# A change to a kernel

A Trainium2 kernel in raw Bass. Each change is traced through the code before it is run; then its result is given, and at the end why.

## The inputs

From the reference program:

~~~python
kernel_name = 'mk_flamingo_gated_d2_seqx_r4_70f2af'
~~~

The reference program's inputs, by name, type and shape:

~~~text
x: float32 [4, 512, 256]
ctx_1024: float32 [4, 64, 256]
mask_1x1xSxS2_ik0: int32 [1, 1, 512, 64]
g_xattn: float32 [2]
g_ffn: float32 [2]
L0_xattn_Wq: float32 [256, 256]
L0_xattn_Wk: float32 [256, 256]
L0_xattn_Wv: float32 [256, 256]
L0_xattn_Wo: float32 [256, 256]
L0_ffn_Wr: float32 [256, 8]
L0_ffn_br: float32 [8]
L0_ffn_W1: float32 [8, 256, 1024]
L0_ffn_b1: float32 [8, 1024]
L0_ffn_W2: float32 [8, 1024, 512]
L0_ffn_b2: float32 [8, 512]
L0_ffn_W3: float32 [8, 512, 256]
L0_ffn_b3: float32 [8, 256]
L1_xattn_Wq_w: float32 [256, 256]
L1_xattn_Wq_b: float32 [256]
L1_xattn_Wk_w: float32 [256, 256]
L1_xattn_Wk_b: float32 [256]
L1_xattn_Wv_w: float32 [256, 256]
L1_xattn_Wv_b: float32 [256]
L1_xattn_Wo_w: float32 [256, 256]
L1_xattn_Wo_b: float32 [256]
L1_ffn_gate_w: float32 [2, 256]
L1_ffn_w1: float32 [2, 256, 1024]
L1_ffn_b1: float32 [2, 1024]
L1_ffn_w2: float32 [2, 1024, 256]
L1_ffn_b2: float32 [2, 256]
L1_ffn_sw1: float32 [256, 1024]
L1_ffn_sb1: float32 [1024]
L1_ffn_sw2: float32 [1024, 256]
L1_ffn_sb2: float32 [256]
~~~

## The kernel

This version passes the check below. Parts that the changes do not touch are left out, as marked.

~~~python
import numpy as np
from contextlib import ExitStack
import concourse.bass as bass
from concourse import mybir
F32 = mybir.dt.float32
F32R = mybir.dt.float32r
BF16 = mybir.dt.bfloat16
I32 = mybir.dt.int32
ALU = mybir.AluOpType
ACT = mybir.ActivationFunctionType
AX = mybir.AxisListType
B, S, D = 4, 512, 256
# ... lines 13 to 15 left out
P = 128
T = B * S
# ... lines 18 to 22 left out
E0, F1, F2 = 8, 1024, 512
E1, FH = 2, 1024
M1, M2, MH = F1 // P, F2 // P, FH // P
SLOT = 256
HALVES = SLOT // P
SLOTS0 = T // SLOT + E0 - 1
# ... lines 29 to 34 left out
BITS = 4
HIDDEN_BANKS = (2, 3, 6, 7)
DRAIN_UNITS = 3
def f32(ap):
    return ap.bitcast(F32)
# ... lines 40 to 88 left out
def sigmoid_attention(nc, k, io):
    QUADS = PAIRS // C
    NORMS = [(0, 0), (1, 0), (2, 0), (3, 0), (0, 1), (1, 1), (2, 1), (3, 1)]
    NTH = {n: i for i, n in enumerate(NORMS)}
# ... lines 93 to 95 left out
    ctx = ExitStack()
    with ctx:
        def sb(name, shape, dt=F32):
            return ctx.enter_context(nc.sbuf_tensor(f"a_{name}", shape, dt))
        def sem(name):
            k["spent"].append(nc.alloc_semaphore(name=f"a_{name}"))
            return k["spent"][-1]
# ... lines 103 to 132 left out
        bn_ok, mv_ok, rs_ok, ln_step = sem("bn_ok"), sem("mv_ok"), sem("rs_ok"), sem("ln_step")
        n1_ok, t1_done, th1_ok, tl1_ok = (sem(n) for n in ("n1_ok", "t1_done", "th1_ok", "tl1_ok"))
# ... lines 135 to 137 left out
        y_done, y_used, lg_done, lg_ok = (sem(n) for n in ("y_done", "y_used", "lg_done", "lg_ok"))
# ... lines 139 to 173 left out
        def _(pool):
# ... lines 175 to 216 left out
            for q in range(1, LAST):
                b, kind = NORMS[q]
# ... lines 219 to 235 left out
        def _(act):
# ... lines 237 to 239 left out
            def q_hi(b):
                act.wait_ge(q_done, b + 1)
                if b >= 2:
                    act.wait_ge(s_done, PAIRS * (b - 1))
                nc.scalar.activation(qT_hi[:, b % 2], ps[:, 2:4, :], ACT.Copy).then_inc(qh_ok, 1)
# ... lines 245 to 285 left out
            def spread(j):
                for a in range(2):
                    r = slice(2 * HD * j, 2 * HD * (j + 1))
                    nc.scalar.activation(kz_hi[r, :, :, j, a, :].rearrange("p c b n -> p (c b) n"),
                                         kT[r].rearrange("p c b n -> p (c b) n"), ACT.Copy, scale=odd[r, a:a + 1]).then_inc(kzh_ok, 1)
# ... lines 291 to 320 left out
        def _(dve):
            def statistics(b, kind):
                q = NTH[b, kind]
                if kind == 0:
                    for i in range(TB):
                        last = nc.vector.bn_stats(ln_st[:, i, :], k["x"][:, b * TB + i, :])
                    last.then_inc(bn_ok, 1)
                dve.wait_ge(bn_ok, 3 * q + 1)
                for i in range(TB):
                    last = nc.vector.bn_aggr(ln_mv[:, q, i, :], ln_st[:, i, :])
                last.then_inc(bn_ok, 1)
                dve.wait_ge(bn_ok, 3 * q + 2)
                nc.vector.tensor_scalar(ln_var[:], ln_mv[:, q, :, 1], EPS, None, ALU.add).then_inc(bn_ok, 1)
                dve.wait_ge(bn_ok, 3 * q + 3)
                nc.vector.tensor_scalar(ln_rstd[:, q].bitcast(I32), ln_var[:].bitcast(I32), -0.5, float(RSQRT_SEED),
                                        ALU.mult, ALU.add).then_inc(mv_ok, 1)
                dve.wait_ge(mv_ok, q + 1)
                if kind or not b:
                    normalise_on_vector(nc, dve, ln_mv[:, q], ln_var[:], last_tmp[:], ln_rstd[:, q], ln_shift[:, q], last_step,
                                        b + kind).then_inc(rs_ok, 1)
            def norm_1(b):
                dve.wait_ge(x_ld[b], 16)
                statistics(b, 0)
# ... lines 344 to 448 left out
        def _(pe):
            def input_T(b):
                if b:
                    pe.wait_ge(n1_ok, b)
                    pe.wait_ge(tl1_ok, b)
                else:
                    pe.wait_ge(n0_ok, 2)
                if b >= 3:
                    pe.wait_ge(th2_ok, b - 2)
                for c in range(C):
                    for i in range(TB):
                        last = nc.tensor.transpose(ps[:, c, i * P:(i + 1) * P], xq[:, i, c * P:(c + 1) * P], k["ident"][:])
                last.then_inc(t1_done, 1)
# ... lines 462 to 493 left out
                        last = nc.tensor.transpose(ps[:, c, i * P:(i + 1) * P], k["xn"][:, b * TB + i, c * P:(c + 1) * P], k["ident"][:])
# ... lines 495 to 551 left out
            for s in range(B + 1):
# ... lines 553 to 563 left out
                if 2 <= s < B:
                    pe.wait_ge(tl1_ok, min(s + 2, B))
# ... lines 566 to 582 left out
def softmax_attention(nc, k, io):
    NORMS = [(0, 0), (1, 0), (2, 0), (3, 0), (0, 1), (1, 1), (2, 1), (3, 1)]
    NTH = {n: i for i, n in enumerate(NORMS)}
# ... lines 586 to 592 left out
    ctx = ExitStack()
    with ctx:
        def sb(name, shape, dt=F32):
            return ctx.enter_context(nc.sbuf_tensor(f"s_{name}", shape, dt))
        def sem(name):
            return ctx.enter_context(nc.semaphore(f"s_{name}"))
# ... lines 599 to 621 left out
        bn_ok, mv_ok, rs_ok, ln_step = sem("bn_ok"), sem("mv_ok"), sem("rs_ok"), sem("ln_step")
        n1_ok, t1_done, th1_ok, tl1_ok = (sem(n) for n in ("n1_ok", "t1_done", "th1_ok", "tl1_ok"))
# ... lines 624 to 628 left out
        y_done, y_used, lg_done, lg_ok = (sem(n) for n in ("y_done", "y_used", "lg_done", "lg_ok"))
        fb_ld, f1_ld, f2_ld = sem("fb_ld"), [sem(f"f1_ld{h}") for h in range(2)], [sem(f"f2_ld{h}") for h in range(2)]
        f1h_ok, f1l_ok, f2h_ok, f2l_ok = (sem(n) for n in ("f1h_ok", "f1l_ok", "f2h_ok", "f2l_ok"))
        u_hb, u_relu, u_hh, u_hl, u_y, u_used = (sem(n) for n in ("u_hb", "u_relu", "u_hh", "u_hl", "u_y", "u_used"))
        WQ, WO = range(2)
        ps = k["ps"]
        kb_ld, ctxh_ok, ctxl_ok, kwh_ok, kwl_ok, kp_done, kT_ok, kzh_ok, kzl_ok, vp_done, vz_ok = (
# ... lines 636 to 641 stand in the diff
        plain = pT[:].rearrange("p j n -> p (j n)")
        kT, kT_hi = (plain[:, a * B * C * KEYS:(a + 1) * B * C * KEYS] for a in range(2))
        kT_lo = oT_lo[:, 0, :]
# ... lines 645 to 652 left out
        block = ctx.enter_context(nc.Block(no_gpsimd_drain=True))
        @block.sync
        def _(sp):
            sp.dma_start(bk[:], io["bk"]).then_inc(kb_ld, 16)
            sp.dma_start(bv[:], io["bv"]).then_inc(kb_ld, 16)
            sp.wait_ge(bo0, 1)
            sp.dma_start(bo[0:1, :], io["bo"]).then_inc(c_ld, 16)
            sp.dma_start(mask_i[:], io["mask"]).then_inc(c_ld, 16)
            sp.dma_start(rw[:], io["rw"][1]).then_inc(c_ld, 16)
            sp.dma_start(bq[:], io["bq"]).then_inc(fb_ld, 16)
            sp.dma_start(k["fb1"][:], io["fb1"]).then_inc(fb_ld, 16)
# ... lines 664 to 670 left out
        def _(pool):
            def gather(b):
                for t in range(b * TB, (b + 1) * TB):
                    pool.indirect_dma_start(out=k["xn"][:, t, :], out_offset=None, in_=k["ys0"],
                                            in_offset=bass.IndirectOffsetOnAxis(ap=k["back0"][:, t:t + 1], axis=0)).then_inc(yg_ok[b], 16)
            def spread(b):
                for c in range(C):
                    last = nc.gpsimd.tensor_tensor(kz_lo[:, b, c].rearrange("p (h n) -> p h n", n=KEYS),
                                                   by_head(f32(kT_lo))[:, b * C + c:b * C + c + 1, :].to_broadcast([P, HPC, KEYS]),
# ... lines 680 to 692 stand in the diff
                if n < NT:
                    pool.wait_ge(mx_ok, n + 1)
                    nc.gpsimd.tensor_tensor(sc[:, n % 3], sc[:, n % 3], top[:, n % 2, :, None].to_broadcast([P, HEADS, KEYS]),
                                            ALU.subtract).then_inc(sub_ok, 1)
# ... lines 697 to 700 left out
                if 1 <= n < B:
                    spread(n)
                if n in W1_AT:
                    h = W1_AT.index(n)
                    pool.wait_ge(f1h_ok, h + 1)
                    nc.gpsimd.tensor_tensor(sw1_lo(h), f32(sw1_lo(h)), f32(sw1_hi(h)), ALU.subtract).then_inc(f1l_ok, 1)
            for h in range(2):
                pool.wait_ge(f2h_ok, h + 1)
                nc.gpsimd.tensor_tensor(sw2_lo(h), f32(sw2_lo(h)), f32(sw2_hi(h)), ALU.subtract).then_inc(f2l_ok, 1)
        @block.scalar
        def _(act):
            def norm(b, kind, out, done):
                q = NTH[b, kind]
                act.wait_ge(rs_ok, q + 1)
# ... lines 715 to 718 left out
            def norm_1(b):
                if b:
                    act.wait_ge(t1_done, b)
                norm(b, 0, xq, n1_ok)
            def transposed_hi(b, done, ok):
                act.wait_ge(done, b + 1)
                nc.scalar.activation(k["xT_hi"][:, :, b * S:(b + 1) * S], ps[:, 0:2, :], ACT.Copy).then_inc(ok, 1)
            def q_hi(b):
                act.wait_ge(q_done, b + 1)
                if b >= 2:
                    act.wait_ge(s_done, TB * (b - 1))
                for m in range(C):
                    last = nc.scalar.activation(qT_hi[:, b % 2, m], ps[:, 2 + m, :], ACT.Identity, bias=bq[:, m:m + 1])
                last.then_inc(qh_ok, 1)
# ... lines 733 to 754 left out
            act.wait_ge(kTh_ok, 1)
            for h in range(HPC):
                nc.scalar.activation(of_head(kz_hi, h), by_head(kT_hi), ACT.Copy, scale=k["head_rows"][:, h:h + 1]).then_inc(kzh_ok, 1)
# ... lines 758 to 769 stand in the diff
                    q_hi(b + 1)
                if r == 3 and 0 <= b - 1 < B:
# ... lines 772 to 787 left out
                if r == 1 and b + 2 < B:
                    norm_1(b + 2)
                if r == 2 and 0 <= b - 2 < B:
                    norm(b - 2, 1, k["xn"][:, (b - 2) * TB:(b - 1) * TB, :], n2_ok)
                if r == 3 and b + 2 < B:
                    transposed_hi(b + 2, t1_done, th1_ok)
# ... lines 794 to 797 left out
                        nc.scalar.activation(sw2_hi(h), f32(sw2_lo(h)), ACT.Copy).then_inc(f2h_ok, 1)
                if n in FIRST:
# ... lines 800 to 806 stand in the diff
                last.then_inc(bn_ok, 1)
                dve.wait_ge(bn_ok, 3 * q + 1)
# ... lines 809 to 814 stand in the diff
                nc.vector.tensor_scalar(ln_rstd[:, q].bitcast(I32), ln_var[:].bitcast(I32), -0.5, float(RSQRT_SEED),
                                        ALU.mult, ALU.add).then_inc(mv_ok, 1)
# ... lines 817 to 823 stand in the diff
                                               in1=xb, op0=ALU.mult, op1=ALU.add).then_inc(xa_ok, 1)
                if b == 0:
# ... lines 826 to 832 stand in the diff
                                        f32(k["xT_hi"][:, :, b * S:(b + 1) * S]), ALU.subtract).then_inc(tl, 1)
            def q_lo(b):
                dve.wait_ge(qh_ok, b + 1)
                for m in range(C):
                    last = nc.vector.scalar_tensor_tensor(out=qT_lo[:, b % 2, m], in0=ps[:, 2 + m, :], scalar=bq[:, m:m + 1],
                                                          in1=f32(qT_hi[:, b % 2, m]), op0=ALU.add, op1=ALU.subtract)
# ... lines 839 to 857 left out
            def residual(b):
                dve.wait_ge(y_done, b + 1)
                xb = k["x"][:, b * TB:(b + 1) * TB, :]
                nc.vector.scalar_tensor_tensor(out=xb, in0=ps[:, 0:2, :].rearrange("p a (t d) -> p (a t) d", d=D), scalar=k["tg"][:, 1:2],
                                               in1=xb, op0=ALU.mult, op1=ALU.add).then_inc(y_used, 1)
                dve.wait_ge(y_used, b + 1)
# ... lines 864 to 867 left out
            def hidden(u):
                if u:
                    dve.wait_ge(u_y, HALVES * u)
                for m in range(MH):
# ... lines 872 to 875 left out
                    nc.vector.tensor_tensor(uh_lo[:, m], u32[:, m % TB, :], f32(uh_hi[:, m]), ALU.subtract).then_inc(u_hl, 1)
            def add_shared(u):
                for t in range(HALVES):
                    dve.wait_ge(u_y, HALVES * u + t + 1)
                    x_tile = k["x"][:, u * HALVES + t, :]
# ... lines 881 to 883 left out
            nc.vector.tensor_tensor(ctx_lo.rearrange("p c b t n -> p (c b) t n"),
                                    k["ctx_raw"][:].rearrange("p c b n -> p (c b) n")[:, :, None, :].to_broadcast([P, C * B, 2, KEYS]),
                                    f32(ctx_hi.rearrange("p c b t n -> p (c b) t n")), ALU.subtract).then_inc(ctxl_ok, 1)
            for w in range(2):
                dve.wait_ge(kwh_ok, w + 1)
                nc.vector.tensor_tensor(kw_lo[:, w], w_raw[:, w], f32(kw_hi[:, w]), ALU.subtract).then_inc(kwl_ok, 1)
            for w in range(2):
                dve.wait_ge(wh_ok, w + 1)
                nc.vector.tensor_tensor(w_lo[:, w], w_raw[:, 2 + w], f32(w_hi[:, w]), ALU.subtract).then_inc(wl_ok, 1)
# ... lines 893 to 897 left out
            nc.vector.tensor_tensor(rw_lo[:], rw[:], f32(rw_hi[:]), ALU.subtract).then_inc(cst_ok, 1)
            nc.vector.tensor_tensor(bo_lo[:], bo[:], f32(bo_hi[:]), ALU.subtract).then_inc(cst_ok, 1)
            nc.vector.tensor_copy(ones_r[:].rearrange("p (a n) -> p a n", a=2), cap[:, 0:1, :].to_broadcast([P, 2, KEYS])).then_inc(cst_ok, 1)
            dve.wait_ge(cst_ok, 6)
# ... lines 902 to 910 stand in the diff
                src = value_rows(b).rearrange("p (j a d) -> p j a d", a=2, d=HD)
                for a in range(2):
                    r = slice(a * KEYS, (a + 1) * KEYS)
# ... lines 914 to 920 stand in the diff
            dve.wait_ge(cap_ok, 2)
            for n in range(TICKS):
                b, r = divmod(n, TB)
                if n < NT:
# ... lines 925 to 938 stand in the diff
                    if b + 2 < B:
                        transposed_lo(b + 2, th1_ok, tl1_ok)
                    if 0 <= b - 1 < B:
                        dve.wait_ge(oh_ok, b)
                        nc.vector.tensor_tensor(oT_lo[:], ps[:, 2:4, :], f32(oT_hi[:]), ALU.subtract).then_inc(ol_ok, 1)
# ... lines 944 to 950 left out
        def _(pe):
            def input_T(b):
                pe.wait_ge(n1_ok, b + 1)
                if b:
                    pe.wait_ge(tl1_ok, b)
                for c in range(C):
                    for i in range(TB):
                        last = nc.tensor.transpose(ps[:, c, i * P:(i + 1) * P], xq[:, i, c * P:(c + 1) * P], k["ident"][:])
                last.then_inc(t1_done, 1)
            def q_proj(b):
                pe.wait_ge(tl1_ok, b + 1)
# ... lines 962 to 1017 left out
                        last = nc.tensor.transpose(ps[:, c, i * P:(i + 1) * P], k["xn"][:, b * TB + i, c * P:(c + 1) * P], k["ident"][:])
# ... lines 1019 to 1042 left out
            def second_layer(u):
                pe.wait_ge(f2l_ok, 2)
                for t in range(HALVES):
                    if u:
                        pe.wait_ge(u_used, HALVES * (u - 1) + t + 1)
# ... lines 1048 to 1059 left out
            for m in range(C):
                for c in range(C):
                    w = slice(m * P, (m + 1) * P)
# ... lines 1063 to 1075 stand in the diff
            pe.wait_ge(cst_ok, 6)
            pe.wait_ge(kzh_ok, HPC)
            scores(0)
            for n in range(TICKS):
# ... lines 1080 to 1091 left out
                if r == 0:
                    if b + 1 < B:
                        q_proj(b + 1)
                    if 0 <= b - 2 < B:
                        pe.wait_ge(tl1_ok, min(b + 2, B))
# ... lines 1097 to 1099 left out
                if r == 1 and 0 <= b - 3 < B:
                    if b == 3:
                        pe.wait_ge(y_used, b - 1)
                    logits(b - 3)
                if r == 2 and b + 2 < B:
                    if b >= 2:
                        pe.wait_ge(y_used, b - 1)
# ... lines 1107 to 1109 left out
                if r == 3 and 0 <= b - 2 < B:
                    pe.wait_ge(tl1_ok, min(b + 3, B))
                    pe.wait_ge(y_used, b - 1)
# ... lines 1113 to 1123 left out
def routing_steps(nc, k, L, sb, sem):
    E = E1 if L else E0
# ... lines 1126 to 1139 left out
    over = sb("over", [P, E, T // SLOT])
    slots = sb("slots", [P, E])
# ... lines 1142 to 1148 left out
        sem(n) for n in ("r_chain", "consts", "oh_ok", "pre_ok", "pos_ok", "scat", "meta_ok"))
# ... lines 1150 to 1152 left out
    def on_pool(pool, meanwhile):
# ... lines 1154 to 1166 left out
        for t in range(NT):
            pool.indirect_dma_start(out=xs, out_offset=bass.IndirectOffsetOnAxis(ap=pos[:, t:t + 1], axis=0),
                                    in_=k["xn"][:, t, :], in_offset=None).then_inc(scat, 16)
# ... lines 1170 to 1174 left out
    def on_dve(dve, between=lambda step: None):
# ... lines 1176 to 1187 left out
        if L:
            link(nc.vector.tensor_reduce(top[:], lg[:], AX.X, ALU.max))
            nc.vector.tensor_tensor(eq[:], lg[:], top[:, :, None].to_broadcast([P, NT, E]), ALU.subtract).then_inc(exp_step, 1)
# ... lines 1191 to 1214 left out
        link(nc.vector.tensor_tensor(tot, tot, slots[:, :, None].to_broadcast([P, E, NT]), ALU.add))
# ... lines 1216 to 1226 left out
def slots_of(nc, eng, meta, e, most):
    word = eng.value_load(meta[0:1, bass.ds(e, 1)], min_val=0, max_val=(((E0 << BITS) + most) << BITS) + most)
    why = "the table is built with these bounds"
    n0 = nc.s_assert_within(eng.snap(word & ((1 << BITS) - 1)), 0, most - 1, skip_runtime_bounds_check_because=why)
    n1 = nc.s_assert_within(eng.snap((word >> BITS) & ((1 << BITS) - 1)), 0, most, skip_runtime_bounds_check_because=why)
    v = nc.s_assert_within(eng.snap(word >> 2 * BITS), 0, E0, skip_runtime_bounds_check_because=why)
    return n0, n1, v
def experts_phase(nc, k, io):
    BL = M1 + M2
    ctx = ExitStack()
    with ctx:
        def sb(name, shape, dt=F32):
            return ctx.enter_context(nc.sbuf_tensor(f"e_{name}", shape, dt))
        def sem(name):
            return ctx.enter_context(nc.semaphore(f"e_{name}"))
        w1_raw, w2_raw, w3_raw = sb("w1_raw", [P, M1, C, P]), sb("w2_raw", [P, M2, M1, P]), sb("w3_raw", [P, M2, D])
        w1_hi, w2_hi, w3_hi = sb("w1_hi", [P, M1, C, P], F32R), sb("w2_hi", [P, M2, M1, P], F32R), sb("w3_hi", [P, M2, D], F32R)
        w1_lo, w2_lo, w3_lo = sb("w1_lo", [P, M1, C, P], F32R), sb("w2_lo", [P, M2, M1, P], F32R), sb("w3_lo", [P, M2, D], F32R)
# ... lines 1245 to 1265 stand in the diff
        ps, meta, xs, ys = k["ps"], k["meta0"], k["xs0"], k["ys0"]
        vz = k["vz"]
        LAST, UNITS = B - 1, T // SLOT
# ... lines 1269 to 1271 left out
        step, over = sb("r_step", [P, UNITS]), sb("r_over", [P, E0, UNITS])
        slots, some, ends, seen, ones, word = (sb(n, [P, w]) for n, w in (
            ("r_slots", E0), ("r_some", E0), ("r_ends", E0 + 1), ("r_prior", E0 + 1), ("r_ones", E0), ("r_word", E0)))
        spare, count = sb("r_spare", [P, E0]), sb("r_count", [P, SLOTS0 + 1])
        past, rowf = sb("r_past", [P, SLOTS0 + 1, E0]), sb("r_rowf", [P, SLOTS0 + 1])
        rows = sb("r_rows", [1, SLOTS0 + 1], I32)
        skip, visit, visit_ok = sb("r_skip", [P, SLOTS0 + 1, E0]), sb("r_visit", [1, SLOTS0 + 1], I32), sem("visit_ok")
        bounds, posy = sb("r_bounds", [P, E0]), sb("r_posy", [P, NT])
        after, gone = sb("r_after", [P, NT, E0]), sb("r_gone", [P, NT])
        consts, r_link, r_oh_ok, r_ranked, r_pos_ok, meta_ok, rows_ok = (
            sem(n) for n in ("consts", "r_link", "r_oh_ok", "r_ranked", "r_pos_ok", "meta_ok", "rows_ok"))
        CONSTS = UNITS + SLOTS0 + 1 + E0 + 4
# ... lines 1284 to 1296 stand in the diff
                        cols = slice(h * M2 // 2, (h + 1) * M2 // 2)
                        sp.dma_start(w2_raw[:, cols], io["W2"][bass.ds(e * P, P), cols]).then_inc(w2_ld[h], 16)
                    sp.wait_ge(w3l_ok, v + 1)
                    sp.dma_start(w3_raw[:], io["W3"][bass.ds(e * P, P)]).then_inc(w3_ld, 16)
                sp.end_ifs()
# ... lines 1302 to 1307 stand in the diff
            sp.wait_ge(fw_st, 16 * 2 * (E1 + 1))
        @block.gpsimd
        def _(pool):
            def bucket_of(s):
                block = pool.value_load(rows[0:1, bass.ds(s, 1)], min_val=0, max_val=E0 * UNITS)
                return xs[bass.ds(block * SLOT, SLOT), :].rearrange("(t p) d -> p t d", p=P)
            def result_of(s):
                return ys[bass.ds((s + 1) * SLOT, SLOT), :].rearrange("(t p) d -> p t d", p=P)
            def slot(s, e=None):
                pool.wait_ge(gt_done, s + 1)
                pool.dma_start(xg[:], bucket_of(s + 1)).then_inc(xg_ld, 16)
# ... lines 1319 to 1325 stand in the diff
            nc.gpsimd.memset(ends[:, 0:1], 0.0).then_inc(consts, 1)
            nc.gpsimd.memset(seen[:, 0:1], 0.0).then_inc(consts, 1)
            nc.gpsimd.memset(meta[:], 0).then_inc(consts, 1)
            for e in range(E0):
                nc.gpsimd.memset(bounds[:, e:e + 1], float((e + 1) * T)).then_inc(consts, 1)
            for j in range(SLOTS0 + 1):
                nc.gpsimd.memset(count[:, j:j + 1], float(j)).then_inc(consts, 1)
            pool.wait_ge(r_pos_ok, 1)
            for t in range(LAST * TB, NT):
                pool.indirect_dma_start(out=xs, out_offset=bass.IndirectOffsetOnAxis(ap=k["pos0"][:, t:t + 1], axis=0),
# ... lines 1336 to 1348 stand in the diff
                with pool.If(n0 < n1):
                    slot(n0, e)
                    with pool.If(n0 + 1 < n1):
                        with pool.Fori(n0 + 1, n1) as s:
                            slot(s)
# ... lines 1354 to 1361 stand in the diff
                for m in range(BL):
                    act.wait_ge(hb_done, s * BL + m + 2)
                    act.wait_ge(hl_ok, s * BL + m + 1)
                    nc.scalar.activation(h32[:, m % RING], ps[:, HIDDEN_BANKS[m % RING], 0:SLOT], ACT.Gelu,
                                         bias=be[:, m:m + 1]).then_inc(gelu_ok, 1)
                    if v is not None and m in W2_AT:
                        i = W2_AT.index(m)
                        if i % 2 == 0:
                            act.wait_ge(w2_ld[i // 2], 16 * v + 16)
                        nc.scalar.activation(w2_hi[:, i], w2_raw[:, i], ACT.Copy).then_inc(w2h_ok, 1)
                    if v is not None and m == W3_AT:
                        act.wait_ge(w3_ld, 16 * v + 16)
                        act.wait_ge(y_done, (s + 1) * HALVES + 1)
                        nc.scalar.activation(w3_hi[:], w3_raw[:], ACT.Copy).then_inc(w3h_ok, 1)
                    if m == M1 - 1:
# ... lines 1377 to 1380 left out
            act.sem_inc(gelu_ok, RING)
# ... lines 1382 to 1384 left out
            def first_weights(v):
                act.wait_ge(w1_ld, 16 * v + 16)
# ... lines 1387 to 1389 left out
            act.wait_ge(zero_ok, 1)
            first_weights(0)
            transposed(0)
            act.wait_ge(meta_ok, 3)
            with act.Fori(0, E0) as e:
# ... lines 1395 to 1401 stand in the diff
                            slot(s)
                    act.end_ifs()
# ... lines 1404 to 1406 left out
        def _(dve):
            def transposed(s):
                dve.wait_ge(gh_ok, s + 1)
                nc.vector.tensor_tensor(gT_lo[:], ps[:, 0, :].rearrange("p (c n) -> p c n", c=C), f32(gT_hi[:]),
# ... lines 1411 to 1417 stand in the diff
            def slot(s, v, first):
                for m in range(BL):
                    n = s * BL + m
                    dve.wait_ge(gelu_ok, n + 1 + RING)
                    nc.vector.tensor_copy(h_hi[:, m], h32[:, m % RING]).then_inc(hh_ok, 1)
                    dve.wait_ge(hh_ok, n + 1)
# ... lines 1424 to 1439 stand in the diff
                nonlocal links
                links += 1
                ins.then_inc(r_link, 1)
# ... lines 1443 to 1451 left out
            link(nc.vector.tensor_reduce(slots[:], over[:], AX.X, ALU.add))
            link(nc.vector.tensor_scalar(some[:], slots[:], 0.0, None, ALU.is_gt))
            link(nc.vector.tensor_tensor_scan(ends[:, 1:E0 + 1], ones[:], slots[:], 0.0, ALU.mult, ALU.add))
# ... lines 1455 to 1462 left out
            link(nc.vector.tensor_scalar(spare[:], slots[:], -1.0, float(UNITS), ALU.mult, ALU.add))
            link(nc.vector.tensor_tensor(past[:], count[:, :, None].to_broadcast([P, SLOTS0 + 1, E0]),
                                         ends[:, None, 1:E0 + 1].to_broadcast([P, SLOTS0 + 1, E0]), ALU.is_ge))
            link(nc.vector.tensor_tensor(skip[:], past[:], spare[:, None, :].to_broadcast([P, SLOTS0 + 1, E0]), ALU.mult))
# ... lines 1467 to 1469 left out
            link(nc.vector.tensor_tensor(past[:], past[:], some[:, None, :].to_broadcast([P, SLOTS0 + 1, E0]), ALU.mult))
# ... lines 1471 to 1480 left out
            def first_weights(v):
                dve.wait_ge(w1_ld, 16 * v + 16)
                nc.vector.tensor_copy(w1_hi[:, 0:Q1], w1_raw[:, 0:Q1]).then_inc(w1q_ok, 1)
                for h in range(W1Q):
                    if h:
                        dve.wait_ge(w1h_ok, (W1Q - 1) * v + h)
                    else:
# ... lines 1488 to 1508 stand in the diff
        def _(pe):
            def transpose_slot(s):
                pe.wait_ge(xg_ld, 16 * s + 16)
                for c in range(C):
                    for t in range(HALVES):
# ... lines 1514 to 1516 left out
            def slot(s, v):
                pe.wait_ge(gl_ok, s + 1)
                for m in range(M1):
                    if m % Q1 == 0:
                        pe.wait_ge(w1l_ok, W1Q * v + m // Q1 + 2)
                    pe.wait_ge(gelu_ok, s * BL + m + 1)
                    for c in range(C):
                        last = mm3(nc, ps[:, HIDDEN_BANKS[m % RING], 0:SLOT], w1_hi[:, m, c], w1_lo[:, m, c], gT_hi[:, c], gT_lo[:, c], c == 0, c == C - 1)
                    last.then_inc(hb_done, 1)
                transpose_slot(s + 1)
                for m in range(M2):
                    pe.wait_ge(gelu_ok, s * BL + M1 + m + 1)
                    out = ps[:, HIDDEN_BANKS[m % RING], 0:SLOT]
                    if m == 0:
                        pe.wait_ge(w2h_ok, v * M2 + 1)
                        for j in range(M1):
                            pe.wait_ge(hl_ok, s * BL + j + 1 + RING)
                            nc.tensor.matmul(out, w2_hi[:, m, j], h_hi[:, j], start=j == 0, stop=False)
                            nc.tensor.matmul(out, w2_hi[:, m, j], h_lo[:, j], start=False, stop=False)
                    pe.wait_ge(w2l_ok, (v + 1) * M2 + m + 1)
                    for j in range(M1):
# ... lines 1538 to 1542 left out
                pe.wait_ge(w3l_ok, v + 2)
                pe.wait_ge(y_used, HALVES * s + 2)
                for j in range(M2):
                    pe.wait_ge(hl_ok, s * BL + M1 + j + 1 + RING)
# ... lines 1547 to 1551 left out
            pe.sem_inc(hb_done, 1)
            pe.sem_inc(y_done, HALVES + 1)
# ... lines 1554 to 1566 left out
def last_ffn_phase(nc, k, io, out):
# ... lines 1568 to 1570 left out
    ctx = ExitStack()
    with ctx:
        def sb(name, shape, dt=F32):
            return ctx.enter_context(nc.sbuf_tensor(f"f_{name}", shape, dt))
        def sem(name):
            return ctx.enter_context(nc.semaphore(f"f_{name}"))
# ... lines 1577 to 1581 left out
        xn = k["xn"][:].rearrange("p t d -> p (t d)")
        xg = xn[:, 12 * D:14 * D].rearrange("p (t d) -> p t d", t=HALVES)
        yo = xn[:, 14 * D:16 * D].rearrange("p (t d) -> p t d", t=HALVES)
        r1_hi, r1_lo = sb("w1_hi", [P, E1, C, FH], F32R), sb("w1_lo", [P, E1, C, FH], F32R)
        r2_hi, r2_lo = (sb(n, [P, 2, FH], F32R) for n in ("w2_hi", "w2_lo"))
# ... lines 1587 to 1601 left out
        RING = len(HIDDEN_BANKS)
# ... lines 1603 to 1605 left out
        b_ld, wh_ok, wl_ok, xg_ld, y_st, got, x_ok, o_st = (
            sem(n) for n in ("b_ld", "wh_ok", "wl_ok", "xg_ld", "y_st", "got", "x_ok", "o_st"))
# ... lines 1608 to 1610 left out
        relu_ok, hh_ok, hl_ok, y_done, y_used = (sem(n) for n in ("relu_ok", "hh_ok", "hl_ok", "y_done", "y_used"))
        ps, meta, xs, ys = k["ps"], k["meta1"], k["xs1"], k["ys1"]
        HALF = [(f, which, h) for f, which in ((0, 1), (1, 1), (0, 0), (1, 0)) for h in range(2)]
        route = routing_steps(nc, k, 1, sb, sem)
        block = ctx.enter_context(nc.Block(no_gpsimd_drain=True))
# ... lines 1616 to 1619 left out
        def _(sp):
            for n, (f, which, h) in enumerate(HALF):
# ... lines 1622 to 1624 left out
                if n == 1:
                    sp.dma_start(b2[:].rearrange("p f d -> p (f d)"), io["fb2"]).then_inc(b_ld, 16)
# ... lines 1627 to 1631 left out
        def _(pool):
            def slot(s):
                pool.wait_ge(gt_done, s + 1)
                pool.dma_start(xg, xs[bass.ds((s + 1) * SLOT, SLOT), :].rearrange("(t p) d -> p t d", p=P)).then_inc(xg_ld, 16)
                pool.wait_ge(y_used, HALVES * (s + PB) + HALVES + 2)
                pool.dma_start(ys[bass.ds(s * SLOT, SLOT), :].rearrange("(t p) d -> p t d", p=P), yo).then_inc(y_st, 16)
            route.pool(pool, lambda: nc.gpsimd.memset(tick[:], 0.0).then_inc(tick_ok, 1))
            pool.dma_start(ys[SLOTS1 * SLOT:(SLOTS1 + 1) * SLOT, :].rearrange("(t p) d -> p t d", p=P), yg[:, 0:HALVES, :]).then_inc(y_st, 16)
            pool.dma_start(xg, xs[0:SLOT, :].rearrange("(t p) d -> p t d", p=P)).then_inc(xg_ld, 16)
            pool.wait_ge(route.meta_ok, 2)
            for e in range(E1):
                n0, n1, _ = slots_of(nc, pool, meta, e, SLOTS1)
# ... lines 1644 to 1658 left out
        def _(act):
# ... lines 1660 to 1679 left out
            for e in range(E1):
                n0, n1, _ = slots_of(nc, act, meta, e, SLOTS1)
# ... lines 1682 to 1689 left out
        def _(dve):
# ... lines 1691 to 1703 left out
            def hidden(q, between=lambda m: None):
                for m in range(MH):
# ... lines 1706 to 1709 left out
                    nc.vector.tensor_tensor(h_lo[:, m], h32[:, m % RING], f32(h_hi[:, m]), ALU.subtract).then_inc(hl_ok, 1)
                    between(m)
            def constant_hidden(e):
                rb_w = rb[:, e * MH:(e + 1) * MH, None].to_broadcast([P, MH, P])
                link(nc.vector.tensor_copy(rb_hi[:], rb_w))
                nc.vector.tensor_tensor(rb_lo[:], rb_w, f32(rb_hi[:]), ALU.subtract).then_inc(rb_ok, 1)
            def add_shared(q, t, x_tile):
                dve.wait_ge(y_done, HALVES * q + t + 1)
                nc.vector.scalar_tensor_tensor(out=x_tile, in0=ps[:, 4 + t, 0:D], scalar=k["tg"][:, 3:4], in1=x_tile,
                                               op0=ALU.mult, op1=ALU.add).then_inc(y_used, 1)
# ... lines 1720 to 1722 left out
            dve.sem_inc(hl_ok, RING)
            dve.sem_inc(y_used, 2)
            route.dve(dve)
            for u in range(PB):
                hidden(u, lambda m: weights_lo(u * MH // 2 + m // 2) if m % 2 else None)
                if u == PB - 1:
                    dve.wait_ge(b_ld, 16)
# ... lines 1730 to 1743 left out
            for e in range(E1):
                n0, n1, _ = slots_of(nc, dve, meta, e, SLOTS1)
                with dve.If(n0 < n1):
                    with dve.Fori(n0, n1) as s:
                        hidden(s + PB)
                        transposed(s + 1)
                        dve.wait_ge(y_st, 16 * s + 16)
                        for t in range(HALVES):
                            dve.wait_ge(y_done, HALVES * (s + PB) + t + 1)
                            nc.vector.tensor_tensor(yo[:, t], ps[:, 4 + t, 0:D], row[:, e], ALU.add).then_inc(y_used, 1)
                dve.end_ifs()
            for u in range(DONE + PB, UNITS):
                hidden(u - DONE + n1)
                if u >= UNITS - 2:
                    dve.wait_ge(y_used, (u - DONE + n1) * HALVES + 2)
# ... lines 1759 to 1765 left out
            dve.wait_ge(y_used, (UNITS - DONE + n1) * HALVES + 2)
            dve.sem_inc(x_ok, 1)
        @block.tensor
        def _(pe):
            def transpose_slot(s):
                pe.wait_ge(xg_ld, 16 * s + 16)
# ... lines 1772 to 1776 left out
            def unit(q, f, xh, xl, between=lambda: None):
# ... lines 1778 to 1784 left out
                for t in range(HALVES):
                    pe.wait_ge(y_used, HALVES * q + t + 1)
                    r = slice(t * P, (t + 1) * P)
                    for j in range(MH):
                        if t == 0:
                            pe.wait_ge(hl_ok, q * MH + j + 1 + RING)
# ... lines 1791 to 1809 left out
            for e in range(E1):
                n0, n1, _ = slots_of(nc, pe, meta, e, SLOTS1)
                with pe.If(n0 < n1):
                    with pe.Fori(n0, n1) as s:
# ... lines 1814 to 1816 left out
            with pe.Fori(DONE + PB, UNITS) as u:
                shared(u + n1 - DONE, u)
def build(nc, io, out):
    ctx = ExitStack()
    with ctx:
        def sb(name, shape, dt=F32):
            return ctx.enter_context(nc.sbuf_tensor(name, shape, dt))
        k = {
            "ps": ctx.enter_context(nc.psum_tensor("psum", [P, 8, 512], F32)),
            "x": sb("x_res", [P, NT, D]),
            "xn": sb("x_norm", [P, NT, D]),
# ... lines 1828 to 1835 left out
            "meta0": sb("meta0", [1, E0 + 2], I32), "meta1": sb("meta1", [1, E1 + 1], I32),
        }
        k["spent"] = []
        table = k["lg1"][:].rearrange("p t e -> p (t e)")
# ... lines 1840 to 1846 stand in the diff
            k[n] = nc.dram_tensor(n, (rows, D), F32, kind="Internal").ap()
        with ExitStack() as inner:
            def isb(name, shape, dt=F32):
                return inner.enter_context(nc.sbuf_tensor(name, shape, dt))
            k["zeros"] = isb("zeros", [P, 1024 // P * D])
            k["xT_hi"], k["xT_lo"] = isb("xT_hi_0", [P, C, T], F32R), isb("xT_lo_0", [P, C, T], F32R)
            sigmoid_attention(nc, k, io)
        k["kz_hi"], k["kz_lo"] = (sb(n, [P, B, C, HPC * KEYS], F32R) for n in ("kz_hi", "kz_lo"))
        k["vz"] = sb("vz", [P, B, PAIRS, 2 * HD])
        experts_phase(nc, k, io)
# ... lines 1857 to 1862 left out
        softmax_attention(nc, k, io)
        last_ffn_phase(nc, k, io, out)
def kernel(**inputs):
# ... lines 1866 to 1903 left out
    io = dict(ap)
# ... lines 1905 to 1907 left out
        io[n] = ap[n].to_broadcast([P, ap[n].shape[1]])
    build(nc, io, out.rearrange(rows, b=B, p=P))
    r = run_bass_kernel_spmd(nc, [{f"in_{n}": v for n, v in arrays.items()}], core_ids=[0])
    return r.results[0]["out_0"].reshape(B, S, D)
~~~

## The check

Each version is built for the chip and then run in the instruction-level simulator with its race detector on. The run must end, and the outputs must be finite and agree with the reference within bounds. A version can fail by a data race, a semaphore race, a deadlock, NaN or inf, wrong values, a read of memory that it has not written, or a refusal by the build. The simulator fills memory that was never written with NaN and refuses most reads of bytes that still belong to an earlier tile.

## Change 1, to the kernel above

~~~diff
--- before.py
+++ after.py
@@ -636,6 +636,7 @@
             sem(n) for n in ("kb_ld", "ctxh_ok", "ctxl_ok", "kwh_ok", "kwl_ok", "kp_done", "kT_ok", "kzh_ok", "kzl_ok",
                              "vp_done", "vz_ok"))
         kTh_ok, kTl_ok = sem("kTh_ok"), sem("kTl_ok")
+        gate, gate_ok = sb("gate", [P, 2]), sem("gate_ok")
         bk, bv = sb("bk", [P, C]), sb("bv", [P, D])
         ctx_hi, ctx_lo = (k[n][:, 0, T // 2:].rearrange("p (c b t n) -> p c b t n", c=C, b=B, t=2) for n in ("xT_hi", "xT_lo"))
         kw_hi, kw_lo = (k[n][:, 1, T // 2:].rearrange("p (w c d) -> p w c d", w=2, c=C) for n in ("xT_hi", "xT_lo"))
@@ -680,13 +681,20 @@
                                                    k["head_rows"][:, :, None].to_broadcast([P, HPC, KEYS]), ALU.mult)
                 last.then_inc(kzl_ok, 1)
             nc.gpsimd.memset(bo[:], 0.0).then_inc(bo0, 1)
+            nc.gpsimd.memset(gate[:], 0.0).then_inc(gate_ok, 1)
+            pool.wait_ge(gate_ok, 1)
+            slots = pool.value_load(k["meta0"][0:1, E0 + 1:E0 + 2], min_val=1, max_val=SLOTS0)
+            pool.wait_ge(k["y0_st"], slots * 16 + 16)
+            nc.gpsimd.tensor_tensor(gate[:, 1:2], gate[:, 0:1], gate[:, 0:1], ALU.add).then_inc(gate_ok, 1)
+            pool.wait_ge(gate_ok, 2)
             gather(0)
             pool.wait_ge(yg_ok[0], 16 * TB)
             gather(1)
+            pool.wait_ge(rs_ok, 1)
+            pool.wait_ge(kTl_ok, 1)
+            spread(0)
             pool.wait_ge(yg_ok[1], 16 * TB)
             gather(2)
-            pool.wait_ge(tl1_ok, 1)
-            spread(0)
             pool.wait_ge(yg_ok[2], 16 * TB)
             gather(3)
             for n in range(NT + 1):
@@ -758,12 +766,12 @@
             norm_1(0)
             transposed_hi(0, t1_done, th1_ok)
             norm_1(1)
+            act.wait_ge(fb_ld, 32)
+            q_hi(0)
+            transposed_hi(1, t1_done, th1_ok)
             for h in range(2):
                 act.wait_ge(f1_ld[h], 16)
                 nc.scalar.activation(sw1_hi(h), f32(sw1_lo(h)), ACT.Copy).then_inc(f1h_ok, 1)
-            act.wait_ge(fb_ld, 32)
-            q_hi(0)
-            transposed_hi(1, t1_done, th1_ok)
             for n in range(TICKS):
                 b, r = divmod(n, TB)
                 if r == 1 and b + 1 < B:
@@ -800,7 +808,7 @@
                     hidden(FIRST[n])
         @block.vector
         def _(dve):
-            def statistics(b, kind):
+            def sums(b, kind):
                 q = NTH[b, kind]
                 for i in range(TB):
                     last = nc.vector.bn_stats(ln_st[:, i, :], k["x"][:, b * TB + i, :])
@@ -809,6 +817,8 @@
                 for i in range(TB):
                     last = nc.vector.bn_aggr(ln_mv[:, q, i, :], ln_st[:, i, :])
                 last.then_inc(bn_ok, 1)
+            def norm_chain(b, kind):
+                q = NTH[b, kind]
                 dve.wait_ge(bn_ok, 3 * q + 2)
                 nc.vector.tensor_scalar(ln_var[:], ln_mv[:, q, :, 1], EPS, None, ALU.add).then_inc(bn_ok, 1)
                 dve.wait_ge(bn_ok, 3 * q + 3)
@@ -817,7 +827,7 @@
                 dve.wait_ge(mv_ok, q + 1)
                 normalise_on_vector(nc, dve, ln_mv[:, q], ln_var[:], ln_tmp[:], ln_rstd[:, q], ln_shift[:, q], ln_step, q).then_inc(rs_ok, 1)
                 dve.wait_ge(rs_ok, q + 1)
-            def norm_1(b):
+            def add_rows(b):
                 dve.wait_ge(yg_ok[b], 16 * TB)
                 xb = k["x"][:, b * TB:(b + 1) * TB, :]
                 nc.vector.scalar_tensor_tensor(out=xb, in0=k["xn"][:, b * TB:(b + 1) * TB, :], scalar=k["tg"][:, 2:3],
@@ -826,7 +836,7 @@
                     dve.wait_ge(kTh_ok, 1)
                     nc.vector.tensor_tensor(kT_lo, kT, kT_hi, ALU.subtract).then_inc(kTl_ok, 1)
                 dve.wait_ge(xa_ok, b + 1)
-                statistics(b, 0)
+                sums(b, 0)
             def transposed_lo(b, th, tl):
                 dve.wait_ge(th, b + 1)
                 nc.vector.tensor_tensor(k["xT_lo"][:, :, b * S:(b + 1) * S], ps[:, 0:2, :],
@@ -902,9 +912,11 @@
             nc.vector.tensor_scalar(cap[:], mask_i[:], 0.0, HUGE - MASKED, ALU.not_equal, ALU.mult).then_inc(cap_ok, 1)
             dve.wait_ge(cap_ok, 1)
             nc.vector.tensor_scalar(cap[:], cap[:], MASKED, None, ALU.add).then_inc(cap_ok, 1)
-            norm_1(0)
-            norm_1(1)
+            add_rows(0)
+            norm_chain(0, 0)
+            add_rows(1)
             transposed_lo(0, th1_ok, tl1_ok)
+            norm_chain(1, 0)
             dve.wait_ge(kb_ld, 32)
             dve.wait_ge(vp_done, B)
             for b in range(B):
@@ -914,7 +926,6 @@
                     last = nc.vector.tensor_tensor(vz[r, b, :, a * HD:(a + 1) * HD], src[r, :, a, :],
                                                    bv[r, :].rearrange("p (j a d) -> p j a d", a=2, d=HD)[:, :, a, :], ALU.add)
                 last.then_inc(vz_ok, 1)
-            norm_1(2)
             dve.wait_ge(fb_ld, 32)
             q_lo(0)
             transposed_lo(1, th1_ok, tl1_ok)
@@ -925,14 +936,17 @@
                     bounded(n)
                 if 1 <= n < NT + 1:
                     reciprocals(n - 1)
-                if r == 0 and 1 <= b < B - 2:
-                    norm_1(b + 2)
+                if r == 0 and b + 2 < B:
+                    add_rows(b + 2)
+                if r == 1 and b + 2 < B:
+                    norm_chain(b + 2, 0)
                 if r == 1:
                     if b + 1 < B:
                         q_lo(b + 1)
                     if 0 <= b - 2 < B:
                         residual(b - 2)
-                        statistics(b - 2, 1)
+                        sums(b - 2, 1)
+                        norm_chain(b - 2, 1)
                 if r == 2 and 0 <= b - 3 < B:
                     logits(b - 3)
                 if r == 3:
@@ -1063,13 +1077,13 @@
                     last = mm3(nc, ps[:, 2 + m, 0:B * KEYS], kw_hi[:, 0, c, w], kw_lo[:, 0, c, w],
                                ctx_hi[:, c, :, 0, :], ctx_lo[:, c, :, 0, :], c == 0, c == C - 1)
             last.then_inc(kp_done, 1)
+            input_T(0)
             pe.wait_ge(kwl_ok, 2)
             for b in range(B):
                 for c in range(C):
                     last = mm3(nc, value_rows(b), ctx_hi[:, c, b].rearrange("p t n -> p (t n)"),
                                ctx_lo[:, c, b].rearrange("p t n -> p (t n)"), kw_hi[:, 1, c, :], kw_lo[:, 1, c, :], c == 0, c == C - 1)
                 last.then_inc(vp_done, 1)
-            input_T(0)
             pe.wait_ge(kT_ok, 1)
             q_proj(0)
             input_T(1)
@@ -1245,21 +1259,23 @@
         W1Q = 4
         Q1 = M1 // W1Q
         W2_AT = (5,M1-1,M1,M1+1)
+        W2_LOW_AT = {M1 - 1: (0, 1), M1: (2,), M1 + 1: (3,)}
         W3_AT = M1 + 2
         FINISH_AT = M1+1
         RING = len(HIDDEN_BANKS)
         w2_ld = [sem(f"w2_ld{h}") for h in range(2)]
-        b12, b3e = sb("b12", [P, E0 * BL]), sb("b3e", [P, D])
+        b3e = sb("b3e", [P, D])
         b3_ld, zero_ok, w1q_ok, fw_st = sem("b3_ld"), sem("zero_ok"), sem("w1q_ok"), sem("fw_st")
         warm = sb("warm", [P, 2])
-        be = sb("be", [P, BL])
+        be, be_next = sb("be", [P, BL]), sb("be_next", [P, BL])
         be_ok = sem("be_ok")
         xg = sb("xg", [P, HALVES, D])
         gT_hi, gT_lo = sb("gT_hi", [P, C, SLOT], F32R), sb("gT_lo", [P, C, SLOT], F32R)
         h32 = sb("h32", [P, RING, SLOT])
         h_hi, h_lo = sb("h_hi", [P, BL, SLOT], F32R), sb("h_lo", [P, BL, SLOT], F32R)
-        yo = sb("yo", [P, HALVES, D])
-        b_ld, w1_ld, w3_ld, xg_ld, y_st = (sem(n) for n in ("b_ld", "w1_ld", "w3_ld", "xg_ld", "y_st"))
+        yo = k["xn"][:, 0:HALVES]
+        b_ld, w1_ld, w3_ld, xg_ld = (sem(n) for n in ("b_ld", "w1_ld", "w3_ld", "xg_ld"))
+        y_st = k["y0_st"]
         w1h_ok, w1l_ok, w2h_ok, w2l_ok, w3h_ok, w3l_ok = (sem(n) for n in ("w1h_ok", "w1l_ok", "w2h_ok", "w2l_ok", "w3h_ok", "w3l_ok"))
         gt_done, gh_ok, gl_ok, hb_done = (sem(n) for n in ("gt_done", "gh_ok", "gl_ok", "hb_done"))
         gelu_ok, hh_ok, hl_ok, y_done, y_used = (sem(n) for n in ("gelu_ok", "hh_ok", "hl_ok", "y_done", "y_used"))
@@ -1284,13 +1300,14 @@
         block = ctx.enter_context(nc.Block(no_gpsimd_drain=True))
         @block.sync
         def _(sp):
-            sp.dma_start(b12[:], io["b12"]).then_inc(b_ld, 16)
             sp.wait_ge(meta_ok, 3)
             with sp.Fori(0, E0) as e:
                 n0, n1, v = slots_of(nc, sp, meta, e, SLOTS0)
                 with sp.If(n0 < n1):
                     sp.wait_ge(w1l_ok, v * W1Q + 1)
                     sp.dma_start(w1_raw[:], io["W1"][bass.ds(e * P, P)]).then_inc(w1_ld, 16)
+                    sp.wait_ge(be_ok, v + 1)
+                    sp.dma_start(be_next[:], io["b12"][:, bass.ds(e * BL, BL)]).then_inc(b_ld, 16)
                     sp.wait_ge(xg_ld, 16)
                     for h in range(2):
                         sp.wait_ge(w2l_ok, v * M2 + (h + 1) * M2 // 2)
@@ -1302,6 +1319,8 @@
             visits = sp.value_load(meta[0:1, E0:E0 + 1], min_val=1, max_val=E0)
             sp.wait_ge(w1l_ok, visits * W1Q + 1)
             sp.dma_start(w1_raw[:], io["W1"][0:P]).then_inc(w1_ld, 16)
+            sp.wait_ge(be_ok, visits + 1)
+            sp.dma_start(be_next[:], io["b12"][:, 0:BL]).then_inc(b_ld, 16)
             for which in range(2):
                 for f in range(E1 + 1):
                     sp.dma_start(k["fw"][which, f], io["fw"][which, f]).then_inc(fw_st, 16)
@@ -1319,7 +1338,7 @@
                 pool.wait_ge(y_used, HALVES * s + HALVES)
                 if e is not None:
                     pool.dma_start(b3e[:], io["b3"][:, bass.ds(e * D, D)]).then_inc(b3_ld, 16)
-                pool.dma_start(result_of(s - 1), yo[:]).then_inc(y_st, 16)
+                pool.dma_start(result_of(s - 1), yo).then_inc(y_st, 16)
             for j in range(UNITS):
                 nc.gpsimd.memset(step[:, j:j + 1], float(j * SLOT)).then_inc(consts, 1)
             nc.gpsimd.memset(ones[:], 1.0).then_inc(consts, 1)
@@ -1336,13 +1355,12 @@
                                         in_=k["xn"][:, t, :], in_offset=None).then_inc(k["scat0"], 16)
             nc.clear_and_free_semaphores(k["spent"])
             nc.gpsimd.memset(warm[:], 0.0).then_inc(zero_ok, 1)
-            nc.gpsimd.memset(yo[:], 0.0).then_inc(zero_ok, 1)
             pool.dma_start(b3e[:], io["b3"][:, 0:D]).then_inc(b3_ld, 16)
-            pool.wait_ge(zero_ok, 2)
-            pool.dma_start(ys[0:SLOT, :].rearrange("(t p) d -> p t d", p=P), yo[:]).then_inc(y_st, 16)
             pool.wait_ge(rows_ok, 1)
             pool.wait_ge(k["scat0"], 16 * NT)
             pool.dma_start(xg[:], bucket_of(0)).then_inc(xg_ld, 16)
+            nc.gpsimd.memset(yo, 0.0).then_inc(zero_ok, 1)
+            pool.wait_ge(zero_ok, 2)
             pool.wait_ge(meta_ok, 3)
             with pool.Fori(0, E0) as e:
                 n0, n1, v = slots_of(nc, pool, meta, e, SLOTS0)
@@ -1354,8 +1372,7 @@
                     pool.end_ifs()
                 pool.end_ifs()
             pool.wait_ge(y_used, HALVES * n1 + HALVES)
-            pool.dma_start(result_of(n1 - 1), yo[:]).then_inc(y_st, 16)
-            pool.wait_ge(y_st, n1 * 16 + 32)
+            pool.dma_start(result_of(n1 - 1), yo).then_inc(y_st, 16)
         @block.scalar
         def _(act):
             def slot(s, v=None):
@@ -1395,7 +1412,7 @@
                 n0, n1, v = slots_of(nc, act, meta, e, SLOTS0)
                 with act.If(n0 < n1):
                     nc.scalar.activation(warm[:, 1:2], warm[:, 0:1], ACT.Gelu)
-                    act.wait_ge(be_ok, v + 1)
+                    act.wait_ge(be_ok, v + 2)
                     slot(n0, v)
                     with act.If(n0 + 1 < n1):
                         with act.Fori(n0 + 1, n1) as s:
@@ -1411,7 +1428,7 @@
                                         ALU.subtract).then_inc(gl_ok, 1)
             def finish(s, loads):
                 dve.wait_ge(b3_ld, 16 * loads)
-                dve.wait_ge(y_st, 16 * s + 16)
+                dve.wait_ge(y_st, 16 * s)
                 for t in range(HALVES):
                     dve.wait_ge(y_done, HALVES * s + t + 2)
                     nc.vector.tensor_tensor(yo[:, t], ps[:, 4 + t, 0:D], b3e[:], ALU.add).then_inc(y_used, 1)
@@ -1424,16 +1441,16 @@
                     nc.vector.tensor_tensor(h_lo[:, m], h32[:, m % RING], f32(h_hi[:, m]), ALU.subtract).then_inc(hl_ok, 1)
                     if m == FINISH_AT and not first:
                         finish(s, v + 2)
-                    if first and m in W2_AT:
-                        i = W2_AT.index(m)
-                        dve.wait_ge(w2h_ok, v * M2 + i + 1)
-                        nc.vector.tensor_tensor(w2_lo[:, i], w2_raw[:, i], f32(w2_hi[:, i]), ALU.subtract).then_inc(w2l_ok, 1)
+                    if first:
+                        for i in W2_LOW_AT.get(m, ()):
+                            dve.wait_ge(w2h_ok, v * M2 + i + 1)
+                            nc.vector.tensor_tensor(w2_lo[:, i], w2_raw[:, i], f32(w2_hi[:, i]), ALU.subtract).then_inc(w2l_ok, 1)
                     if first and m == W3_AT:
                         dve.wait_ge(w3h_ok, v + 1)
                         nc.vector.tensor_tensor(w3_lo[:], w3_raw[:], f32(w3_hi[:]), ALU.subtract).then_inc(w3l_ok, 1)
                     if m == M1 - 1:
                         transposed(s + 1)
-            for start, by in ((hl_ok, RING), (w1l_ok, 1), (w2l_ok, M2), (w3l_ok, 1)):
+            for start, by in ((hl_ok, RING), (w1l_ok, 1), (w2l_ok, M2), (w3l_ok, 1), (be_ok, 1)):
                 dve.sem_inc(start, by)
             links = 0
             def link(ins):
@@ -1488,21 +1505,24 @@
                         dve.wait_ge(w1q_ok, v + 1)
                     w = slice(h * Q1, (h + 1) * Q1)
                     nc.vector.tensor_tensor(w1_lo[:, w], w1_raw[:, w], f32(w1_hi[:, w]), ALU.subtract).then_inc(w1l_ok, 1)
+            def biases(v):
+                dve.wait_ge(b_ld, 16 * v + 16)
+                nc.vector.tensor_copy(be[:], be_next[:]).then_inc(be_ok, 1)
             first_weights(0)
             transposed(0)
-            finish(0, 1)
-            dve.wait_ge(b_ld, 16)
+            dve.sem_inc(y_used, HALVES)
+            biases(0)
             with dve.Fori(0, E0) as e:
                 n0, n1, v = slots_of(nc, dve, meta, e, SLOTS0)
                 with dve.If(n0 < n1):
-                    dve.wait_ge(gelu_ok, n0 * BL + RING)
-                    nc.vector.tensor_copy(be[:], b12[:, bass.ds(e * BL, BL)]).then_inc(be_ok, 1)
                     slot(n0, v, True)
                     with dve.If(n0 + 1 < n1):
                         with dve.Fori(n0 + 1, n1) as s:
                             slot(s, v, False)
                     dve.end_ifs()
                     first_weights(v + 1)
+                    dve.wait_ge(gelu_ok, n1 * BL + RING)
+                    biases(v + 1)
                     finish(n1, v + 2)
                 dve.end_ifs()
         @block.tensor
@@ -1840,7 +1860,7 @@
         k["r_rank"] = table[:, 0:E0]
         k["r_seen"], k["r_base"] = (table[:, a:a + E0 // 2].bitcast(BF16) for a in (E0, 2 * E0))
         k["back0"] = k["pos1"]
-        k["scat0"] = ctx.enter_context(nc.semaphore("scat0"))
+        k["scat0"], k["y0_st"] = (ctx.enter_context(nc.semaphore(n)) for n in ("scat0", "y0_st"))
         k["wa_ld"], k["ctx_ld"] = (ctx.enter_context(nc.semaphore(n)) for n in ("wa_ld", "ctx_ld"))
         k["fw"] = nc.dram_tensor("fw", (2, E1 + 1, P, 2 * FH), F32, kind="Internal").ap()
         for n, rows in (("xs0", E0 * T + SLOT), ("ys0", (SLOTS0 + 2) * SLOT), ("xs1", (SLOTS1 + 1) * SLOT), ("ys1", (SLOTS1 + 1) * SLOT)):
~~~

### Trace

1. Hunks, in the diff's order.
 - Softmax: new `gate [P, 2]` and `gate_ok`.
 - Softmax Pool: reads `meta0[0, E0+1]`, waits on `y0_st`, and does an add on `gate` before `gather(0)`. `spread(0)` moves up behind `rs_ok` and `kTl_ok`.
 - Softmax ACT: `q_hi(0)` and `transposed_hi(1)` go ahead of the two `sw1_hi` copies.
 - Softmax DVE: `statistics` splits into `sums` and `norm_chain`, and `norm_1` becomes `add_rows`. Batch 2 moves into the tick loop.
 - Softmax PE: `input_T(0)` precedes the value projection.
 - Experts: `b12` becomes `be_next`, loaded by SP per visit. `yo` becomes `k["xn"][:, 0:HALVES]`, and `y_st` becomes the longer-lived `y0_st`.
 - Experts Pool: the first zero store and the last wait go.
 - Experts DVE: `w2_lo` pieces 0 and 1 both fall at m=7, `finish(0, 1)` becomes `dve.sem_inc(y_used, HALVES)`, and `biases` is new.
 - Build: `y0_st` joins `scat0`.

2. Can the `y0_st` count be met exactly? With N slots, `slot(s)` stores once each, `result_of(s - 1)`, and the tail stores `result_of(n1 - 1)`. That makes N+1 stores, 16N+16, against `slots * 16 + 16`. For N=1: `ys[0:256]` and `ys[256:512]`, 32 against 32. For N=15: 256 against 256. The old total 16N+32 had the removed zero store in it. The writer of `meta0[0, E0+1]` is in left-out lines; the shape `[1, E0 + 2]` already has that column.

3. Is the new `yo` free? `xn` tiles 0 and 1 are scatter sources. Pool runs `pool.wait_ge(k["scat0"], 16 * NT)` before `memset(yo, 0.0)`, so every scatter has landed. `zero_ok >= 2` comes before `slot(0)`'s store reads the zeros. In softmax, `gather(0)` overwrites `xn` only after the full `y0_st` count, when the last store has read it. That reuse is ordered.

4. Does `finish(s)` overwrite `yo` under a store? `finish(1)` waits `y_st >= 16`, which is `slot(0)`'s store. `slot(1)`'s store needs `y_used >= 4`, that is the initial 2 plus `finish(1)`'s 2. Only s stores exist when `finish(s)` waits for 16*s, so the count cannot be filled by a later one. PE's wait `HALVES * s + 2` is 2 at s=0, met by the increment. Its banks 4 and 5 no longer have a dummy reader to wait for.

5. Bias counts. `be_ok` starts at 1. SP visit 0 needs 1 and loads `be_next`; `biases(0)` needs `b_ld >= 16` and raises `be_ok` to 2; ACT visit 0 needs 2. SP visit 1 needs 2. After visit 0, DVE waits `gelu_ok >= n1 * BL + RING`, so every Gelu that reads `be` is done before `biases(1)` overwrites it. After the loop SP waits `visits + 1` and issues load number visits+1, which the last `biases` takes. This balances, and `be_next` is overwritten only after its copy.

6. `W2_LOW_AT`: at m=7 DVE waits `w2h_ok >= 4v + 2`. ACT makes piece 0 at m=5 and piece 1 at m=7 after its own Gelu 7, with no need of DVE's later work. PE takes `w2_lo` only after first-layer work. M1=8 gives keys 7, 8 and 9, and pieces 0 to 3 are each done once. No cycle.

7. Which waits left with `finish(0, 1)`? It held `dve.wait_ge(b3_ld, 16 * loads)` with loads=1, `y_st >= 16` and `y_done`. The `y_st` part went with its store. The `b3_ld` part did not: Pool still runs `pool.dma_start(b3e[:], io["b3"][:, 0:D]).then_inc(b3_ld, 16)`. Then `slot(n0, e)` at s=0 waits `y_used >= 2` and issues a second load into the same `b3e`. Before, `y_used >= 2` implied that DVE had seen the first load complete. Now `dve.sem_inc(y_used, HALVES)` gives those 2 with no look at `b3_ld`.

8. Does anything else order the two writes of `b3e`? Pool's waits in between are `rows_ok`, `scat0`, `zero_ok`, `meta_ok`, `gt_done` and `y_used`; none is `b3_ld`. The next printed wait is `finish(s, v + 2)` at 32, met when both have landed in either order. Sharing a queue is no substitute: the Trainium skill's page on DMA says two DMAs through the same engine are not ordered in their writes, and that the completion semaphore is the ordering a kernel author has.

9. Could `gt_done` carry the order indirectly? It follows `xg_ld >= 16`, a later Pool DMA whose increments are strongly ordered per engine, so on silicon the first `b3e` data has very probably landed. That is an order through another DMA's increment, not through `b3_ld`. Whether the race detector credits it no printed line shows. If it follows completion semaphores, the pair is write against write on `b3e`, on every schedule. Values would most likely be right either way.

10. Softmax start-up order. PE: key projection, `input_T(0)` on `n1_ok >= 1`. That needs `rs_ok >= 1` from `norm_chain(0, 0)`, behind `add_rows(0)`, which needs `yg_ok[0]` and `kTh_ok`. These hang on `kp_done`, already issued, and on `gather(0)`. DVE's `vp_done` wait stands after `norm_chain(1, 0)`, so the moved transpose closes no loop. Pool issues `gather(1)` before it waits `rs_ok`, so `add_rows(1)` is served. ACT's `q_hi(0)` needs `q_proj(0)`, which needs `tl1_ok >= 1`, given before `norm_chain(1, 0)`. No deadlock.

11. Banks there: `input_T(0)` writes 0 and 1, the key projection 2 and 3. The definition of `value_rows` is left out.

12. `bn_ok`: q=0 gives 1, 2, 3, then `sums(1)` 4, 5 and its chain 6. Batch 2 is at n=0 and n=1 (7, 8, 9), batch 3 at n=4 and n=5 (10, 11, 12), and kind 1 starts at n=9 with q=4. The order matches `3 * q`. `norm_1(2)` on ACT at n=1 waits `rs_ok >= 3`, given by DVE's n=1 chain.

13. `spread(0)` reads `kT_lo`, written by DVE under `kTl_ok`; the new `kTl_ok` wait covers it directly. `gate` is written before its read under `gate_ok`, in SBUF on GpSimd, a legal place.

14. Weighing. Counts, buffers and start-up order hold. The one loose place is `b3e`: its first load lost its only direct waiter, and the second load overwrites the same bytes. The forecast is a data race between those two DMAs, with a real chance that the detector accepts the order through `xg_ld` and `gt_done`, in which case the version should pass.

Verdict before the run: it fails with a data race (chance of passing: 45 in 100).

### Result

The version passed the check. It also gave the right result on a Trainium2 chip.

## Why change 1 passed

A near version failed with a data race:

~~~text
RaceCondition: Single-core race (core 0)
WRITE(ys0) without proper synchronization with prior op WRITE(ys0) that updates y0_st to 16, but this WRITE only waited on y0_st >= 0. Both are SDMA packets (numbered per (queue, engine) ring, over the whole run, in the order their producers registered them): prior is packets on SWDGE queue 0 (qPoolDynamic) engines 0,1,2,3,4,5,6,7,8,9,10,11,12,13,14,15 (#18 on engine 0); current is packets on SWDGE queue 0 (qPoolDynamic) engines 0,1,2,3,4,5,6,7,8,9,10,11,12,13,14,15 (#21 on engine 0): same ring (engine 0), but no packet from #18 up to (not including) #21 carries DMB or WB, and a bit on the lat [cut]
[cut]
~~~

From that version to this one:

~~~diff
--- before.py
+++ after.py
@@ -685,5 +685,5 @@
             pool.wait_ge(gate_ok, 1)
             slots = pool.value_load(k["meta0"][0:1, E0 + 1:E0 + 2], min_val=1, max_val=SLOTS0)
-            pool.wait_ge(k["y0_st"], slots * 16 + 32)
+            pool.wait_ge(k["y0_st"], slots * 16 + 16)
             nc.gpsimd.tensor_tensor(gate[:, 1:2], gate[:, 0:1], gate[:, 0:1], ALU.add).then_inc(gate_ok, 1)
             pool.wait_ge(gate_ok, 2)
@@ -1362,5 +1362,4 @@
             nc.gpsimd.memset(yo, 0.0).then_inc(zero_ok, 1)
             pool.wait_ge(zero_ok, 2)
-            pool.dma_start(ys[0:SLOT, :].rearrange("(t p) d -> p t d", p=P), yo).then_inc(y_st, 16)
             pool.wait_ge(meta_ok, 3)
             with pool.Fori(0, E0) as e:
@@ -1430,5 +1429,5 @@
             def finish(s, loads):
                 dve.wait_ge(b3_ld, 16 * loads)
-                dve.wait_ge(y_st, 16 * s + 16)
+                dve.wait_ge(y_st, 16 * s)
                 for t in range(HALVES):
                     dve.wait_ge(y_done, HALVES * s + t + 2)
~~~

The easiest place to break is the first rows of `ys`. `slot(0)` stores `result_of(s - 1)`, that is `ys[0:256]`, and waits on `y_used`. Change 1 replaces `finish(0, 1)`, which waited on `y_st`, by `dve.sem_inc(y_used, HALVES)`, so that wait no longer implies a landed store.

The near version still issued `pool.dma_start(ys[0:SLOT, :]...)` first: two writes to the same rows. The message names them: the second "only waited on y0_st >= 0", and the shared ring gave no order. Here that store is gone. In the experts phase `slot(0)` is now the only writer of those rows, and it is ordered behind `pool.wait_ge(zero_ok, 2)`. The counts follow: N+1 stores make `slots * 16 + 16`, and `finish(s)` waits `16 * s`.

`b3e` is also loaded twice, but between its loads stand the `xg` load and `pool.wait_ge(gt_done, s + 1)`, with PE waiting on `xg_ld`. The DMA page says a semaphore increment lands only after every earlier write from that SDMA engine; both are 128-partition loads issued by Pool, so likely on the same engines. In the near version the zero store was issued after that `xg` load, so it had no such cover. That the checker accepted `b3e` this way is likely; no message names it.

The trace in hindsight. The facts in step 8 are right, but the answer it implies, that nothing else orders the two loads, was not borne out by the run, and step 14 ranked it first. It listed `gt_done` among Pool's waits and dismissed it because "none is `b3_ld`", assuming that only a load's own semaphore can order it. The page cited there also says that the increment is strongly ordered behind all earlier writes of its engine. The printed order is `b3e` load, `xg[:], bucket_of(0)` load, then `pool.wait_ge(gt_done, s + 1)`, with PE's `pe.wait_ge(xg_ld, 16 * s + 16)` behind it.

Step 9 found exactly this chain but left it as doubtful; it should have counted more towards a pass. "On every schedule" was not supported.

Step 2 counted the stores rightly and noted the removed zero store, yet did not ask whether `ys[0:256]` now had one writer in the experts phase, which is the point the near version fails on. The counts in steps 4, 5 and 12 hold.

To carry over. When a wait that covered a DMA is replaced by a bare `sem_inc`, list each DMA it covered and look for a second write to the same bytes. A later DMA of the same queue and the same engines whose semaphore is waited on can still order an earlier one, but not one issued after it.
